# A change to a kernel

A Trainium2 kernel in raw Bass. Each change is traced through the code before it is run; then its result is given, and at the end why.

## The inputs

From the reference program:

~~~python
kernel_name = 'mk_seq_postln_d1_jaxref_r8_d1e1ea'
~~~

The reference program's inputs, by name, type and shape:

~~~text
L0_attn_x: float32 [2, 1024, 256]
L0_attn_wq_w: float32 [256, 256]
L0_attn_wq_b: float32 [256]
L0_attn_wk_w: float32 [64, 256]
L0_attn_wk_b: float32 [64]
L0_attn_wv_w: float32 [64, 256]
L0_attn_wv_b: float32 [64]
L0_attn_cp_w: float32 [256, 256]
L0_attn_cp_b: float32 [256]
L0_ffn_gate_w: float32 [16, 256]
L0_ffn_gate_b: float32 [16]
L0_ffn_w1_shared: float32 [256, 176]
L0_ffn_w2_shared: float32 [176, 256]
L0_ffn_w3_shared: float32 [256, 176]
L0_ffn_w1_routed: float32 [16, 256, 176]
L0_ffn_w2_routed: float32 [16, 176, 256]
L0_ffn_w3_routed: float32 [16, 256, 176]
~~~

## The kernel

This version passes the check below. Parts that the changes do not touch are left out, as marked.

~~~python
from contextlib import ExitStack
import concourse.bass as bass
import numpy as np
from concourse import mybir
F32 = mybir.dt.float32
F32R = mybir.dt.float32r
BF16 = mybir.dt.bfloat16
U16 = mybir.dt.uint16
U32 = mybir.dt.uint32
ALU = mybir.AluOpType
ACT = mybir.ActivationFunctionType
AX_X = mybir.AxisListType.X
P = 128
B, T, C = 2, 1024, 256
NH, G = 16, 4
NKV = NH // G
HD = C // NH
KVW = NKV * HD
KC = C // P
TT = T // P
HALF = 512
NHALF = T // HALF
TH = HALF // P
NE, HID, TOPK = 16, 176, 4
# ... lines 25 to 31 left out
GROUPS = B * T // HALF
PROBROWS = 3 * NE
PAIRS = ((0, 0), (0, 1), (0, 2), (1, 0), (1, 1), (2, 0))
ROWS = len(PAIRS) * HD
MROWS = 2
QROWS = ROWS + MROWS
NSLOT = 3
# ... lines 39 to 45 stand in the diff
REG = B * T + P
META = 3 * TOPK
ROW = C + META
NTILE = 2 * -(-(B * T * TOPK // P + NE) // 2)
NRP = NTILE // 2
NSHP = NT // 2
# ... lines 52 to 54 left out
FAR = B * T * TOPK
NXS, NYS, NSEL, AHEAD = 3, 2, 6, 3
NSCAT = 8
HEADGROUPS = [(b, q, g) for b in range(B) for q in range(NHALF) for g in range(NKV)]
NK = len(HEADGROUPS)
def max_units(q):
    if q:
        return [(i, (h,), c, HALF, c0) for i in range(TH, TT) for h in range(G) for c0, c in ((0, HALF), (HALF, (i + 1) * P - HALF))]
    units = [(0, (0, 1, 2, 3), P, P, 0)] + [(1, (h, h + 1), 2 * P, 2 * P, 0) for h in (0, 2)]
    units += [(i, (h,), (i + 1) * P, HALF, 0) for i in (2, 3) for h in range(G)]
    return units
# ... lines 66 to 75 stand in the diff
def rows_items(b, q):
    items = []
    for s in range(TH + 3):
        for lag, name in ((0, "yT"), (1, "cp"), (2, "ln"), (3, "x1T")):
            if 0 <= s - lag < TH:
                items.append((name, b, q * TH + s - lag))
    items += [("gate", b, q), ("route", b, q), ("rank", b, q)]
    return items + ([("list", 0)] if (b, q) == (B - 1, NHALF - 2) else [])
S_KINDS = ("proj", "v", "smax", "mrow", "norm", "cp", "gate", "rank", "list")
T_KINDS = ("wT", "xT", "st", "yT", "x1T")
STEPS = [(k, n) for k, (_, q, _) in enumerate(HEADGROUPS) for n in range(len(exp_steps(q)))]
# ... lines 87 to 90 left out
def span(kind, item):
    if kind == "xT":
        return 0.44, 0.48, 0
    if kind == "proj":
# ... lines 95 to 97 left out
    if kind == "smax":
        q = HEADGROUPS[item[1]][1]
        i, heads, n, _, c0 = max_units(q)[item[2]]
        extra = 0.7 if item[2] == len(max_units(q)) - 1 else 0
        return len(heads) * (n / 2400 + (0.062 if c0 + n == (i + 1) * P else 0.009)), 0, (len(heads) * n + 65) / 960 + extra
    if kind == "mrow":
        return 0.15, 0, 0.3
    if kind in ("st", "pv"):
        n = HALF - exp_steps(HEADGROUPS[item[1]][1])[item[2]][1]
# ... lines 107 to 113 stand in the diff
    return ("st", k, len(exp_steps(HEADGROUPS[k][1])) - 1, G - 1)
def weight_units():
    after = {("wA", 0, 3): [("evac", 0)]}
    units = [("wA", 3 * c, min(3 * c + 3, NX)) for c in range(6)]
    units += [("wB", 3 * c, min(3 * c + 3, NX)) for c in range(6)]
    units += [("wU", e) for e in range(10)]
    projected = [("split", B - 1, m, half) for m in range(KC + 1) for half in range(NHALF)] + [("v", B - 1), ("wT", 3)]
    after[("wB", 0, 3)] = projected
    after[("wU", 1)] = [("kload", B - 1, half) for half in range(NHALF)]
    after[("wU", 2)] = [("pv", NK // B - 1, len(exp_steps(1)) - 1)]
    after[("wU", 5)] = [("qload", s) for s in range(NK // 2)]
# ... lines 125 to 134 stand in the diff
        need = []
        if kind == "proj":
            _, b, m, half = item
            need = [("xT", b, KC - 1, half), ("wT", 1)]
            if b:
                need += [("kload", b - 1, half), ("qload", 2 * half), ("qload", 2 * half + 1)]
        elif kind == "v":
            need = [("xT", item[1], KC - 1, NHALF - 1), ("wT", 2)]
        elif kind == "xT" and item[1]:
            need = [("v", item[1] - 1), ("proj", item[1] - 1, KC, 1)]
        elif kind == "split":
            need = [("proj",) + item[1:]]
        elif kind == "kload":
            need = [("split", item[1], 0, item[2])]
            if item[1:] == (0, 0):
                need.append(("split", 0, 1, 0))
        elif kind == "qload":
            s = item[1]
            b, q, g = HEADGROUPS[2 * s]
            need = [("split", b, 1 + g // 2, q)]
            if s >= NSLOT:
                last = 2 * (s - NSLOT) + 1
                need.append(("st", last, len(exp_steps(HEADGROUPS[last][1])) - 1, G - 1))
# ... lines 158 to 163 stand in the diff
                need.append(("mrow", item[1] - 1))
        elif kind == "st":
            _, k, n, h = item
            need = [("mrow", k)]
            step = STEP_NO[(k, n)]
            if step >= NPROB:
                need.append(("pv",) + STEPS[step - NPROB])
        elif kind == "pv":
            _, k, n = item
            need = [("st", k, n, G - 1), ("v", HEADGROUPS[k][0])]
            if n == 0 and k:
                need.append(("evac", k - 1))
        elif kind == "evac":
            need = [("pv", item[1], len(exp_steps(HEADGROUPS[item[1]][1])) - 1)]
            if item[1] >= 2:
                need.append(("norm", item[1] - 2))
        elif kind == "norm":
            need = [("evac", item[1])]
            b, q, _ = HEADGROUPS[item[1]]
            if b:
                need.append(("yT", b - 1, q * TH + TH - 1))
        elif kind == "yT":
            _, b, i = item
            need = [("norm", (b * NHALF + i // TH) * NKV + NKV - 1)]
        elif kind == "cp":
            need = [("yT",) + item[1:], ("wT", 3)]
        elif kind == "ln":
            need = [("cp",) + item[1:]]
        elif kind == "x1T":
            need = [("ln",) + item[1:]]
        elif kind == "gate":
            need = [("x1T", item[1], item[2] * TH + TH - 1)]
        elif kind == "route":
            need = [("gate",) + item[1:]]
        elif kind == "rank":
            need = [("route",) + item[1:]]
        elif kind == "list":
            need = [("rank", B - 1, NHALF - 2)]
# ... lines 202 to 223 left out
    def put(item):
# ... lines 225 to 239 left out
        if kind in ("split", "cp") or kind == "st" and item[3] == G - 1 and exp_steps(HEADGROUPS[item[1]][1])[item[2]][2]:
# ... lines 241 to 248 left out
        elif kind in ("kload", "qload"):
            clock["sp"] = end = t if item == ("qload", 0) else t + 0.65 * len(PAIRS)
            end += LAND
        elif kind == "mrow":
            clock["sp"] = max(clock["sp"], end) + 0.65
            end = clock["sp"] + LAND - 0.65
        elif kind in ("ln", "gate"):
            clock["sp"] = max(clock["sp"], end) + 0.65
        done[item] = end
        seq.append(item)
        if kind == "rank":
            scatters.extend((end, ("scat",) + item[1:] + (n,)) for n in range(TH * TOPK))
    def scatter():
        at_, item = scatters.pop(0)
        seq.append(item)
        clock["pool"] = max(clock["pool"], at_) + 1.05
    def behind(last):
        busy = clock["pe"]
        if background and (last or clock["sp"] <= busy and len(parts) < 3
                           and all(done.get(n, busy + 1.0) <= busy for n in background[0][1])):
            u = background.pop(0)[0]
            if u == ("wB", 0, 3):
                clock["pool"] = max(clock["pool"], clock["pe"]) + 3.7
                seq.append(("wzero",))
            clock["sp"] = max(clock["sp"], clock["pe"]) + (2.6 if u[0] == "wB" else 1.3)
            seq.append(("wload",) + u)
            parts.append((clock["sp"] + LAND_W, u))
        if lows and (last or lows[0][0] <= busy and clock["dve"] <= busy + 0.3):
            u = lows.pop(0)[1]
# ... lines 278 to 285 stand in the diff
                lows.append((clock["act"] + HOP, u))
            else:
                clock["pool"] = max(clock["pool"], clock["act"]) + 1.7
            seq.append(("wsplit",) + u)
        if scatters and (last or max(scatters[0][0], clock["pool"]) <= busy + 1.0):
            scatter()
    exps = [("st", k, n, h) for k, n in STEPS for h in range(G)]
    pvs = [("pv", k, n) for k, n in STEPS]
    loads = []
    for s in range(NK // 2):
        b, q, g = HEADGROUPS[2 * s]
        if g == 0:
            loads.append(("kload", b, q))
# ... lines 299 to 316 stand in the diff
        found = []
        for rank, stream in enumerate(streams):
            if at[rank] == len(stream):
                continue
            item = stream[at[rank]]
# ... lines 322 to 324 left out
            wait = max(0.0, t - clock["pe"])
            for engine, kinds in (("act", ("split", "evac")), ("dve", ("ln", "route"))):
                if item[0] in kinds:
                    wait = max(0.0, ready(item) - max(clock[engine], clock["pe"]))
            if stream is ahead and at[-1] < len(exps) and clock["dve"] - clock["pe"] > pace:
                wait = max(wait, 0.3)
            found.append((wait if wait > 0.05 else 0.0, rank))
        return sorted(found)
    def take(rank):
        item = streams[rank][at[rank]]
        at[rank] += 1
        put(item)
        for e, busy in enumerate(span(item[0], item)):
            left[e] -= busy
        behind(False)
    def kept():
        return (dict(clock), {k: list(v[-4:]) for k, v in rings.items()}, len(seq), list(at), list(left),
                [list(v) for v in (background, parts, lows, scatters)])
    def back(state):
        clock.update(state[0])
        for k, v in state[1].items():
            rings[k][:] = v
        for item in seq[state[2]:]:
# ... lines 348 to 364 left out
    while True:
# ... lines 366 to 370 left out
        if len(near) > 1:
            best = min(((reach(c[1], far), c) for c in near))[1]
        take(best[1])
    while background or parts or lows or scatters:
# ... lines 375 to 377 left out
def rows_steps():
    b, q = B - 1, NHALF - 1
    steps = []
    for s in range(TH + 3):
        steps.append([(name, b, q * TH + s - lag) for lag, name in ((0, "yT"), (1, "cp"), (2, "ln"), (3, "x1T"))
# ... lines 383 to 385 left out
SEQ = plan()
# ... lines 387 to 393 left out
S_NO, T_NO = count(*S_KINDS), count(*T_KINDS)
BEFORE_LATE = {"S": sum(i[0] in S_KINDS for i in SEQ), "T": sum(i[0] in T_KINDS for i in SEQ)}
PV_NO, EVAC_NO = count("pv"), count("evac")
PROJ_NO, CP_NO, LN_NO = count("proj"), count("cp"), count("ln")
SEL_NO = {item: n + 1 for n, item in enumerate(
    i for i in SEQ if i[0] == "st" and i[3] == G - 1 and exp_steps(HEADGROUPS[i[1]][1])[i[2]][2])}
# ... lines 400 to 406 stand in the diff
AORDER = [u for u in WORDER if u[0] != "wB"]
BORDER = [u for u in WORDER if u[0] == "wB"]
def attention_moe(nc, x, wq_w, wq_b, wk_w, wk_b, wv_w, wv_b, cp_w, cp_b, gate_w, gate_b,
                  w1_shared, w2_shared, w3_shared, w1_routed, w2_routed, w3_routed,
                  rot_q, rot_k, expert_of, iota_e, out):
    xs_dram = nc.dram_tensor("xs_scratch", (NX * REG, ROW), F32, kind="Internal").ap()
    y4_dram = nc.dram_tensor("y4_scratch", (FAR, C), F32, kind="Internal").ap()
    ctx = ExitStack()
    with ctx:
        def sem(name):
            return ctx.enter_context(nc.semaphore(name))
# ... lines 418 to 420 left out
        def sb(name, shape, dt=F32):
            width = 2 if dt is BF16 else 4
            size = -(-int(np.prod(shape[1:])) * width // 32) * 32
# ... lines 424 to 431 left out
        ones_b = sb("ones_b", [P, P], BF16)
# ... lines 433 to 437 left out
        gb_b = sb("gb_b", [P, NE])
        iota_b = sb("iota_b", [P, NE])
        regb = sb("regb", [P, NE])
        m128 = sb("m128", [P, NE])
        one16 = sb("one16", [P, NE])
        base = sb("base", [P, NE])
# ... lines 444 to 494 left out
        weights = place[0]
        wB = sb("wB", [P, NX, C], F32R)
# ... lines 497 to 509 left out
        wq_n = sb("wq_n", [P, KC, C])
        wk_n = sb("wk_n", [KVW, C])
# ... lines 512 to 514 left out
        rq = sb("rq", [P, KC, P])
        rk = sb("rk", [KVW, KVW])
        bq_n = sb("bq_n", [P, KC])
        bk_n = sb("bk_n", [KVW, 1])
# ... lines 519 to 524 left out
        xT = sb("xT", [P, KC, T])
        rest = sb("rest", [P, NREST, HALF])
        kp = sb("kp", [KVW, 3, T], BF16)
        KS = [sb("KS0", [QROWS, NKV, T], BF16)]
        V = [sb("V0", [P, TT, NKV, 2 * HD])]
        wU_at = weights + NX * C * 4
# ... lines 531 to 534 left out
        KS.append(sb("KS1", [QROWS, NKV, T], BF16))
        V.append(sb("V1", [P, TT, NKV, 2 * HD]))
        y = [sb(f"y{i}", [P, TH, C]) for i in range(2)]
        O = sb("O", [P, 2, HALF])
        yT = sb("yT", [P, 2, KC, P])
# ... lines 540 to 551 left out
        psG = pb("psG", [P, 2, 2, P], F32, moe)
        psR2 = pb("psR2", [P, HALF], F32, moe)
        psY = pb("psY", [P, 2, HALF], F32, moe)
        moe.close()
        att = ExitStack()
        psS = pb("psS", [P, 4, HALF], F32, att)
# ... lines 558 to 569 stand in the diff
        s_T = sem("s_T")
        s_Tfree = sem("s_Tfree")
        s_part1 = sem("s_part1")
        s_part2 = sem("s_part2")
        s_part3 = sem("s_part3")
        s_kload = [[sem(f"s_kload{b}_{h}") for h in range(NHALF)] for b in range(B)]
# ... lines 576 to 646 left out
        def loads_of(u):
            return {"wA": 2 if u[1] == 0 else 1, "wB": 4 if u[1] == 0 else 2, "wU": 2}[u[0]]
        @block.sync
        def _(sp):
            def xload(b, half):
                t0 = b * T + half * HALF
# ... lines 653 to 670 stand in the diff
            def queries_part(s, part):
                b, q, g = HEADGROUPS[2 * s]
                m = g // 2
                sp.wait_ge((s_part1, s_part2, s_part3)[part], PROJ_NO[("proj", b, 1 + m, q)])
                for a, pair in enumerate(PAIRS):
                    if pair[0] == part:
                        sp.dma_start(QS[a * HD:(a + 1) * HD, QAT[s % NSLOT], :, :],
                                     qp[:, m, part, q * HALF:(q + 1) * HALF]).then_inc(s_qload[s % NSLOT], 16)
            def load_weights(u):
# ... lines 680 to 688 left out
                if u[0] == "wA":
                    parts = [(wA_raw[:, :, 1, :], slice(0, KA))]
                else:
                    parts = [(wB_raw[0:KB, :, :], slice(KA, HID)), (wB_raw[KB2:KB2 + KB, :, :], slice(KA, HID))]
                for to, rows in parts:
                    if lo == 0:
                        sp.dma_start(to[:, 0, :], w2_shared[rows, :]).then_inc(s, 16)
                    e0 = max(lo, 1)
                    sp.dma_start(to[:, e0:hi, :],
                                 w2_routed[e0 - 1:hi - 1, rows, :].rearrange("e h d -> h e d")).then_inc(s, 16)
            def freed(u):
                if u == ("wB", 0, 3):
                    sp.wait_ge(s_wzero, 1)
                    sp.wait_ge(s_part3, len(PROJ_NO))
                    sp.wait_ge(s_Sfree, max(S_NO[("v", B - 1)], S_NO[("proj", B - 1, KC, 1)]))
                    sp.wait_ge(s_Tfree, T_NO[("wT", 3)])
                elif u == ("wU", 1):
                    for half in range(NHALF):
                        sp.wait_ge(s_kload[B - 1][half], 16 * len(PAIRS))
                elif u == ("wU", 2):
                    sp.wait_ge(s_pv, PV_NO[("pv", NK // B - 1, len(exp_steps(1)) - 1)])
# ... lines 710 to 712 left out
                elif u in (("wU", 7), ("wU", 9)):
                    last = 11 if u[1] == 7 else 13
                    sp.wait_ge(s_pv, PV_NO[("pv", last, len(exp_steps(HEADGROUPS[last][1])) - 1)])
            def run(item):
# ... lines 717 to 723 left out
                elif kind == "qload":
                    s = item[1]
                    if s >= NSLOT:
                        last = 2 * (s - NSLOT) + 1
                        sp.wait_ge(s_T, T_NO[("st", last, len(exp_steps(HEADGROUPS[last][1])) - 1, G - 1)])
# ... lines 729 to 734 left out
                    if s == 3:
                        sp.wait_ge(s_const, CONSTS)
                        sp.dma_start(xs_dram[NE * REG:NE * REG + NE * P, :].rearrange("(m p) c -> p m c", p=P),
                                     padrow[:, :].unsqueeze(1).to_broadcast([P, NE, ROW])).then_inc(s_pad, 16)
# ... lines 739 to 755 left out
            def pads(e0):
                if e0 == 0:
                    sp.wait_ge(s_bi, 1)
                _, rows = nc.values_load_multi_w_load_instructions(
# ... lines 760 to 768 left out
            for n in range(NRP):
# ... lines 770 to 773 left out
                if n % 2 == 0:
                    _, rows = nc.values_load_multi_w_load_instructions(
# ... lines 776 to 780 left out
                for t in range(2):
                    sp.dma_start(xs[:, n % NXS, t, :], xs_dram[bass.ds(rows[2 * (n % 2) + t], P), :]).then_inc(s_xs[n % NXS], 16)
# ... lines 783 to 797 left out
        def _(pool):
            chain = [0]
            def link(ins):
                chain[0] += 1
                ins.then_inc(s_pool, 1)
                pool.wait_ge(s_pool, chain[0])
            for m in (ident, ident_b, mask_b, padrow):
                nc.gpsimd.memset(m[:, :], 0.0).then_inc(s_const, 1)
            for m in (tri_b, ones_b):
                nc.gpsimd.memset(m[:, :], 1.0).then_inc(s_const, 1)
            pool.wait_ge(s_const, 6)
            for m in (ident, ident_b):
                nc.gpsimd.affine_select(out=m[:, :], in_=m[:, :], compare_op=ALU.not_equal, fill=1.0, base=0,
                                        pattern=[[-1, P]], channel_multiplier=1).then_inc(s_const, 1)
            nc.gpsimd.affine_select(out=mask_b[:, :], in_=mask_b[:, :], compare_op=ALU.is_ge, fill=NEG, base=0,
                                    pattern=[[-1, P]], channel_multiplier=1).then_inc(s_const, 1)
            nc.gpsimd.affine_select(out=tri_b[:, :], in_=tri_b[:, :], compare_op=ALU.is_ge, fill=0.0, base=-1,
                                    pattern=[[1, P]], channel_multiplier=-1).then_inc(s_const, 1)
            nc.gpsimd.memset(eps_pow[:, :], -0.5).then_inc(s_const, 1)
            nc.gpsimd.memset(padrow[:, ID], -1.0).then_inc(s_const, 1)
            pool.dma_start(cp_n[:, :, :], cp_w.rearrange("(m p) c -> p m c", p=P)).then_inc(s_wload2, 16)
            pool.dma_start(cpb_b[:, :], cp_b.partition_broadcast(P)).then_inc(s_wload2, 16)
            pool.dma_start(gb_b[:, :], gate_b.partition_broadcast(P)).then_inc(s_wload2, 16)
            pool.dma_start(iota_b[:, :], iota_e.partition_broadcast(P)).then_inc(s_wload2, 16)
            nc.gpsimd.iota(x1row[:, :, DT], pattern=[[P * TOPK, NT], [1, TOPK]], base=-FAR, channel_multiplier=TOPK,
                           allow_small_or_imprecise_dtypes=True).then_inc(s_const, 1)
            nc.gpsimd.iota(jcol[:, :], pattern=[[0, 1]], base=0, channel_multiplier=1,
# ... lines 825 to 830 stand in the diff
                if n == 0:
                    pool.wait_ge(s_slot, h + 1)
                    pool.wait_ge(s_const, CONSTS)
                nc.gpsimd.indirect_dma_start(
                    xs_dram, bass.IndirectOffsetOnAxis(ap=slotu[:, h, i, k:k + 1], axis=0),
                    x1row[:, tile_of(b, q * TH + i), :], None, bounds_check=NX * REG - 1,
                    oob_is_err=False).then_inc(s_scat[h], 16)
            def run(item):
                kind = item[0]
                if kind == "split":
                    _, b, m, half = item
                    n = PROJ_NO[("proj", b, m, half)] - 1
                    rows = KVW if m == 0 else P
                    part = (kp if m == 0 else qp[:, m - 1, :, :])[:, :, half * HALF:(half + 1) * HALF]
                    pool.wait_ge(s_part2, n + 1)
                    nc.gpsimd.tensor_tensor(part[:, 2, :], rest[0:rows, n % NREST, :], part[:, 1, :], ALU.subtract).then_inc(s_part3, 1)
                elif kind == "norm":
                    b, i = divmod(item[1], NHALF * NKV)
                    if item[1] == 0:
                        pool.wait_ge(s_wload2, 16 * WLOADS2)
                    if i == 0:
                        pool.wait_ge(s_T, T_NO[("xT", b, KC - 1, NHALF - 1)])
                    row = x1[:, tile_of(b, i), :]
                    nc.gpsimd.tensor_tensor(row, row, cpb_b[:, :], ALU.add).then_inc(s_res, 1)
                elif item in SEL_NO:
                    _, k, n, _ = item
                    pool.wait_ge(s_Tfree, T_NO[item])
# ... lines 858 to 864 left out
                elif kind == "wzero":
                    pool.wait_ge(s_part3, len(PROJ_NO))
                    pool.wait_ge(s_Sfree, max(S_NO[("v", B - 1)], S_NO[("proj", B - 1, KC, 1)]))
# ... lines 868 to 883 left out
            def choose(n):
# ... lines 885 to 889 left out
                link(nc.gpsimd.tensor_tensor(prs[:, j, :, :, :], xs[:, n % NXS, :, C + TOPK:ROW].rearrange("p t (a k) -> p t a k", a=2),
                                             eqs[:, j, :, :].unsqueeze(2).to_broadcast([P, 2, 2, TOPK]), ALU.mult))
                for k in (2, 1):
                    link(nc.gpsimd.tensor_tensor(prs[:, j, :, :, 0:k], prs[:, j, :, :, 0:k], prs[:, j, :, :, k:2 * k], ALU.add))
                nc.gpsimd.tensor_scalar(dst[:, j, :], prs[:, j, :, 1, 0], float(FAR), None, ALU.add).then_inc(s_sel, 1)
# ... lines 895 to 901 left out
            for n in range(NSCAT):
                scatter_rows(B - 1, NHALF - 1, n)
            for n in range(AHEAD):
                choose(n)
            for n in range(NRP):
                if n + AHEAD < NRP:
                    choose(n + AHEAD)
                send(n)
                if NSCAT + n < TH * TOPK:
                    scatter_rows(B - 1, NHALF - 1, NSCAT + n)
            for n in range(NSHP):
                pool.wait_ge(s_var2, n + 1)
# ... lines 914 to 922 stand in the diff
                kind = item[0]
                if kind in T_KINDS:
                    ps = psR2 if item in LATE else psT[:, (T_NO[item] - 1) % 3, :]
                if kind == "st":
                    _, k, n, h = item
                    c0 = exp_steps(HEADGROUPS[k][1])[n][1]
# ... lines 929 to 931 left out
                    act.wait_ge(s_T, T_NO[item])
                    nc.scalar.activation(prob[:, step % NPROB, h, 0:HALF - c0], ps[:, 0:HALF - c0], ACT.Exp).then_inc(s_Tfree, 1)
                elif kind == "evac":
                    k = item[1]
                    if k >= 2:
                        act.wait_ge(s_S, S_NO[("norm", k - 2)])
                    act.wait_ge(s_pv, PV_NO[("pv", k, len(exp_steps(HEADGROUPS[k][1])) - 1)])
                    nc.scalar.copy(O[:, k % 2, :], psO[:, :]).then_inc(s_evac, 1)
                elif kind == "wT":
                    act.wait_ge(s_T, T_NO[item])
                    if item[1] == 0:
                        nc.scalar.copy(wqT[:, :, :], ps.rearrange("p (k o) -> p k o", k=KC)).then_inc(s_Tfree, 1)
                    elif item[1] == 1:
# ... lines 945 to 947 left out
                        nc.scalar.copy(bk[:, :], ps[0:KVW, o + KC:o + KC + 1]).then_inc(s_Tfree, 1)
                        act.wait_ge(s_Tfree, T_NO[item])
                    elif item[1] == 2:
                        o = KC * KVW
                        nc.scalar.copy(wvT[:, :, :], ps[:, 0:o].rearrange("p (k o) -> p k o", k=KC)).then_inc(s_bias, 1)
                        nc.scalar.copy(gwT[:, :, :], ps[:, o:o + KC * NE].rearrange("p (k o) -> p k o", k=KC)).then_inc(s_Tfree, 1)
                    else:
                        nc.scalar.copy(cpT[:, :, :], ps.rearrange("p (k o) -> p k o", k=KC)).then_inc(s_Tfree, 1)
                elif kind == "xT":
                    _, b, k, half = item
                    if b and (k, half) == (0, 0):
                        act.wait_ge(s_S, max(S_NO[("v", b - 1)], S_NO[("proj", b - 1, KC, 1)]))
                    act.wait_ge(s_T, T_NO[item])
                    nc.scalar.copy(xT[:, k, half * HALF:(half + 1) * HALF], ps).then_inc(s_Tfree, 1)
                elif kind == "proj":
                    _, b, m, half = item
                    rows = KVW if m == 0 else P
# ... lines 965 to 975 left out
                elif kind == "split":
                    _, b, m, half = item
                    n = PROJ_NO[("proj", b, m, half)] - 1
                    rows = KVW if m == 0 else P
                    part = (kp if m == 0 else qp[:, m - 1, :, :])[:, :, half * HALF:(half + 1) * HALF]
                    act.wait_ge(s_Sfree, S_NO[("proj", b, m, half)])
                    nc.scalar.copy(part[:, 1, :], rest[0:rows, n % NREST, :]).then_inc(s_part2, 1)
                elif kind == "yT":
                    act.wait_ge(s_T, T_NO[item])
                    nc.scalar.copy(yT[:, item[2] % 2, :, :], ps[:, 0:C].rearrange("p (k t) -> p k t", k=KC)).then_inc(s_Tfree, 1)
                elif kind == "x1T":
# ... lines 987 to 990 left out
                    act.wait_ge(s_T, T_NO[item])
                    nc.scalar.copy(x1T[:, :, (i % TH) * P:(i % TH + 1) * P],
                                   ps[:, 0:C].rearrange("p (k t) -> p k t", k=KC)).then_inc(s_Tfree, 1)
# ... lines 994 to 997 left out
                elif kind == "wsplit":
                    u = item[1:]
                    act.wait_ge(s_w[u], 16 * loads_of(u))
                    if u[0] == "wB":
# ... lines 1002 to 1004 left out
                        nc.scalar.copy(wB[0:KB2, u[1]:u[2], :], wB_raw[0:KB2, u[1]:u[2], :]).then_inc(s_whi, 1)
# ... lines 1006 to 1070 left out
                    nc.scalar.activation(row, sum_bank(n) if t else row, ACT.Identity, scale=rs2[:, n, t:t + 1],
                                         bias=sh2[:, n, t:t + 1]).then_inc(s_norm2, 1)
        @block.vector
        def _(dve):
            chain = [0]
            def link(ins):
# ... lines 1077 to 1092 stand in the diff
                    dve.wait_ge(s_S, S_NO[item])
# ... lines 1094 to 1099 stand in the diff
                    rows = KVW if m == 0 else P
                    part = (kp if m == 0 else qp[:, m - 1, :, :])[:, :, half * HALF:(half + 1) * HALF]
                    bias = bk[:, 0:1] if m == 0 else bq[:, m - 1:m]
                    dve.wait_ge(s_part1, n + 1)
                    if n >= NREST:
                        dve.wait_ge(s_part3, n - NREST + 1)
                    nc.vector.scalar_tensor_tensor(out=rest[0:rows, n % NREST, :], in0=ps[0:rows, 0:HALF], scalar=bias,
                                                   in1=part[:, 0, :], op0=ALU.add, op1=ALU.subtract).then_inc(s_Sfree, 1)
                elif kind == "v":
                    b = item[1]
                    nc.vector.tensor_tensor(V[b][:, :, :, 0:HD], ps[:, 0:HALF].rearrange("p (i v d) -> p i v d", i=TT, v=NKV),
                                            bv_b[:, :].rearrange("p (v d) -> p v d", v=NKV).unsqueeze(1)
                                            .to_broadcast([P, TT, NKV, HD]), ALU.add).then_inc(s_Sfree, 1)
                elif kind == "smax":
                    _, k, n = item
                    q = HEADGROUPS[k][1]
                    i, heads, cols, dist, c0 = max_units(q)[n]
# ... lines 1117 to 1121 left out
                    if n == len(max_units(q)) - 1:
# ... lines 1123 to 1126 left out
                        link(nc.vector.tensor_scalar(M2[:, 0, :], mx, -1.0, None, ALU.mult))
                        nc.vector.scalar_tensor_tensor(out=M2[:, 1, :], in0=mx, scalar=-1.0, in1=M2[:, 0, :],
                                                       op0=ALU.mult, op1=ALU.subtract).then_inc(s_m2, 1)
# ... lines 1130 to 1134 left out
                elif kind == "norm":
                    k = item[1]
                    b, q, g = HEADGROUPS[k]
                    if g == 0 and k >= 2 * NKV:
                        dve.wait_ge(s_T, T_NO[("yT", b - 1, q * TH + TH - 1)])
                    if k:
                        dve.wait_ge(s_Sfree, S_NO[("norm", k - 1)])
# ... lines 1142 to 1144 left out
                    nc.vector.tensor_tensor(y[q][:, :, g * KVW:(g + 1) * KVW].rearrange("p i (h d) -> p i h d", h=G),
                                            ps[:, :, :, 0:HD], rc4.to_broadcast([P, TH, G, HD]), ALU.mult).then_inc(s_Sfree, 1)
                elif kind == "cp":
# ... lines 1148 to 1152 left out
                    nc.vector.tensor_tensor(r[:, n % 3, :], ps[:, 0:C], x1[:, tile_of(b, i), :], ALU.add).then_inc(s_Sfree, 1)
# ... lines 1154 to 1156 left out
                    nc.vector.tensor_scalar(ve1[:, n % 3, :], mv1[:, n % 3, 1:2], EPS, None, ALU.add).then_inc(s_var, 1)
                elif kind == "ln":
# ... lines 1159 to 1161 left out
                    nc.vector.tensor_scalar(x1[:, tile_of(b, i), :], r[:, n % 3, :], mv1[:, n % 3, 0:1], rs1[:, n % 3, 0:1],
                                            ALU.subtract, ALU.mult).then_inc(s_x1, 1)
                elif kind == "gate":
                    nc.vector.tensor_copy(lg[:, :, :], ps[:, 0:TH * NE].rearrange("p (i e) -> p i e", i=TH)).then_inc(s_Sfree, 1)
                elif kind == "route":
# ... lines 1167 to 1185 left out
                    with nc.allow_low_precision("0 or 1 and their sums below 2, exact in bf16"):
                        nc.vector.tensor_reduce(out=pick[:, :, :], in_=hit[:, :, :, :].rearrange("p i k e -> p i e k"),
                                                op=ALU.add, axis=AX_X).then_inc(s_pick, 1)
# ... lines 1189 to 1192 left out
                elif kind == "rank":
# ... lines 1194 to 1197 left out
                    nc.vector.tensor_tensor(base[:, :], ps[:, TH * NE:TH * NE + NE], base[:, :], ALU.add).then_inc(s_Sfree, 1)
# ... lines 1199 to 1216 left out
            def tile_list(item):
                rest_of = item in LATE
                dve.wait_ge(s_Sfree, S_NO[item])
                if rest_of:
                    nc.vector.tensor_copy(BI[:, :], base[0:1, :]).then_inc(s_bi, 1)
# ... lines 1222 to 1243 left out
                nc.vector.tensor_copy(rep[:, 1, :], er[:, 3:4].to_broadcast([P, P])).then_inc(s_rep, 1)
# ... lines 1245 to 1256 left out
            def product(m):
# ... lines 1258 to 1260 left out
                nc.vector.tensor_tensor(z[:, :, :], h1[:, :, :], psH[:, :, HID:2 * HID], ALU.mult).then_inc(s_z, 1)
# ... lines 1262 to 1285 left out
            def scaled(m):
                dve.wait_ge(s_down, m + 1)
                if shared(m):
# ... lines 1289 to 1292 left out
                    for t, s in enumerate((s_y0, s_y1)):
                        row = x1[:, 2 * n + t, :]
                        nc.vector.scalar_tensor_tensor(out=row, in0=psY[:, t, 0:C], scalar=0.5, in1=row,
                                                       op0=ALU.mult, op1=ALU.add).then_inc(s, 1)
# ... lines 1297 to 1301 left out
                nc.vector.tensor_scalar(ys[:, n % NYS, 1, :], psY[:, 1, 0:C], prs[:, n % NSEL, 1, 0, 0:1], None,
                                        ALU.mult).then_inc(s_y1, 1)
# ... lines 1304 to 1326 left out
            def token_sums(n):
                i = 2 * n
                dve.wait_ge(s_y4a[n], 16)
                link(nc.vector.tensor_tensor(y4[:, i, 0:2, :], y4[:, i, 0:2, :], y4[:, i, 2:4, :], ALU.add))
                link(nc.vector.tensor_tensor(y4[:, i, 0, :], y4[:, i, 0, :], y4[:, i, 1, :], ALU.add))
                link(nc.vector.tensor_tensor(x1[:, i, :], x1[:, i, :], y4[:, i, 0, :], ALU.add))
# ... lines 1333 to 1339 left out
                nc.vector.tensor_scalar(ve2[:, n, :], mv2[:, n, :, 1], EPS, None, ALU.add).then_inc(s_var2, 1)
            def shifts(n):
                dve.wait_ge(s_rstd2, n + 1)
                nc.vector.scalar_tensor_tensor(out=sh2[:, n, :], in0=mv2[:, n, :, 0], scalar=-1.0, in1=rs2[:, n, :],
                                               op0=ALU.mult, op1=ALU.mult).then_inc(s_shift, 1)
            dve.wait_ge(s_y0, NPAIR)
            dve.wait_ge(s_y1, NPAIR)
            for n in range(NSHP):
                token_sums(n)
                if n:
                    shifts(n - 1)
            shifts(NSHP - 1)
# ... lines 1352 to 1358 stand in the diff
                    ps = psR if kind in S_KINDS else psR2
                    if kind in S_KINDS:
                        pe.wait_ge(s_Sfree, S_NO[item] - 1)
                    else:
                        pe.wait_ge(s_Tfree, T_NO[item] - 1)
                elif kind in S_KINDS:
                    if S_NO[item] > 4:
                        pe.wait_ge(s_Sfree, S_NO[item] - 4)
                    ps = psS[:, (S_NO[item] - 1) % 4, :]
                elif kind in T_KINDS:
                    if T_NO[item] > 3:
                        pe.wait_ge(s_Tfree, T_NO[item] - 3)
                    ps = psT[:, (T_NO[item] - 1) % 3, :]
                if kind == "st":
                    _, k, n, h = item
                    b, q, g = HEADGROUPS[k]
# ... lines 1375 to 1377 left out
                    mm(ps[:, 0:HALF - c0], KS[b][:, g, j * P:(j + 1) * P],
                       QS[:, QAT[(k // 2) % NSLOT], g % 2 * G + h, c0:HALF], start=True, stop=True).then_inc(s_T, 1)
                elif kind == "pv":
                    _, k, n = item
                    b, q, g = HEADGROUPS[k]
# ... lines 1383 to 1388 left out
                    else:
                        pe.wait_ge(s_Tfree, T_NO[st])
# ... lines 1391 to 1395 left out
                elif kind == "smax":
                    _, k, n = item
                    b, q, g = HEADGROUPS[k]
                    i, heads, cols, dist, c0 = max_units(q)[n]
# ... lines 1400 to 1404 left out
                    for e, h in enumerate(heads):
                        last = mm(ps[:, e * dist:e * dist + cols],
                                  QS[0:ROWS, QAT[(k // 2) % NSLOT], g % 2 * G + h, (i - TH * q) * P:(i - TH * q + 1) * P],
                                  KS[b][0:ROWS, g, c0:c0 + cols], start=True, stop=not masked)
                        if masked:
                            d = e * dist + cols - P
                            last = mm(ps[:, d:d + P], ident_b[:, :], mask_b[:, :], start=False, stop=True)
                    last.then_inc(s_S, 1)
                elif kind == "mrow":
# ... lines 1414 to 1416 left out
                elif kind == "norm":
                    k = item[1]
                    pe.wait_ge(s_evac, k + 1)
                    for i in range(TH):
                        last = nc.tensor.transpose(ps[:, i * P:(i + 1) * P], O[:, k % 2, i * P:(i + 1) * P], ident[:, :])
                    last.then_inc(s_S, 1)
# ... lines 1423 to 1434 stand in the diff
                            mm(ps[:, o + m:o + m + 1], rq[:, m, :], bq_n[:, m:m + 1], start=True, stop=True)
                        last = mm(ps[0:KVW, o + KC:o + KC + 1], rk[:, :], bk_n[:, :], start=True, stop=True)
                    elif item[1] == 2:
                        pe.wait_ge(s_wload1, 16 * WLOADS1)
                        for k in range(KC):
# ... lines 1440 to 1442 left out
                    else:
                        pe.wait_ge(s_wload2, 16 * WLOADS2)
# ... lines 1445 to 1449 left out
                elif kind == "xT":
                    _, b, k, half = item
                    pe.wait_ge(s_x[b][half], 16)
                    for i in range(TH):
                        last = nc.tensor.transpose(ps[:, i * P:(i + 1) * P],
                                                   x1[:, tile_of(b, half * TH + i), k * P:(k + 1) * P], ident[:, :])
                    last.then_inc(s_T, 1)
                elif kind == "proj":
# ... lines 1458 to 1464 stand in the diff
                    last.then_inc(s_S, 1)
                elif kind == "v":
                    pe.wait_ge(s_Tfree, T_NO[("xT", item[1], KC - 1, NHALF - 1)])
                    if item[1] == 0:
                        pe.wait_ge(s_Tfree, T_NO[("wT", 2)])
                    for i in range(TT):
                        for k in range(KC):
                            last = mm(ps[:, i * KVW:(i + 1) * KVW], xT[:, k, i * P:(i + 1) * P], wvT[:, k, :],
                                      start=(k == 0), stop=(k == KC - 1))
                    last.then_inc(s_S, 1)
                elif kind == "yT":
                    _, b, i = item
                    k = (b * NHALF + i // TH) * NKV + NKV - 1
                    pe.wait_ge(s_Sfree, S_NO[("norm", k)])
# ... lines 1479 to 1481 left out
                elif kind == "cp":
                    _, b, i = item
                    pe.wait_ge(s_Tfree, max(T_NO[("yT", b, i)], T_NO[("wT", 3)]))
                    for k in range(KC):
                        last = mm(ps[:, 0:C], yT[:, i % 2, k, :], cpT[:, k, :], start=(k == 0), stop=(k == KC - 1))
# ... lines 1487 to 1494 left out
                elif kind == "gate":
                    _, b, q = item
                    pe.wait_ge(s_Tfree, T_NO[("x1T", b, q * TH + TH - 1)])
# ... lines 1498 to 1521 left out
            pe.wait_ge(s_Tfree, BEFORE_LATE["T"])
            pe.wait_ge(s_evac, NK)
# ... lines 1524 to 1541 left out
            def up(m):
# ... lines 1543 to 1561 left out
                for t in range(2):
                    e = expert(m, t)
                    parts = [(a, k, n) for a, n in ((xh, 0), (xh, 1), (xl, 0)) for k in range(KC)]
# ... lines 1565 to 1616 left out
    half = HD // 2
# ... lines 1618 to 1632 left out
def kernel(**inputs):
# ... lines 1634 to 1639 left out
    for name, a in [(n, _np.ascontiguousarray(inputs[n])) for n in _INS] + shape_constants():
# ... lines 1641 to 1643 left out
        args.append(nc.dram_tensor(f"in_{name}_dram", a.shape, _mybir.dt.from_np(a.dtype), kind="ExternalInput").ap())
    args.append(nc.dram_tensor("out_0_dram", (B * T, C), _mybir.dt.float32, kind="ExternalOutput").ap())
# ... lines 1646 to 1648 left out
~~~

## The check

Each version is built for the chip and then run in the instruction-level simulator with its race detector on. The run must end, and the outputs must be finite and agree with the reference within bounds. A version can fail by a data race, a semaphore race, a deadlock, NaN or inf, wrong values, a read of memory that it has not written, or a refusal by the build. The simulator fills memory that was never written with NaN and refuses most reads of bytes that still belong to an earlier tile.

## Change 1, to the kernel above

~~~diff
--- before.py
+++ after.py
@@ -39,7 +39,8 @@
 NPROB = 3
 assert NHALF * NKV == TT
 NREST = 4
-WLOADS, WLOADS1, WLOADS2 = 7, 3, 4
+WLOADQ, WLOADK, WLOADS1, WLOADS2 = 2, 5, 3, 4
+WARM = 9
 NT = B * TT
 NX = NE + 1
 KA, KB, KB2 = P, HID - P, 64
@@ -66,10 +67,9 @@
 def exp_steps(q):
     return [(j, max(0, P * (j - TH * q)), j >= TH * q) for j in range(TH * (q + 1))]
 def first_items(b):
-    items = [("xT", b, k, 0) for k in range(KC)] + [("proj", b, 0, 0), ("proj", b, 1, 0)]
-    items += [("xT", b, k, 1) for k in range(KC)]
-    if b == 0:
-        items = [("wT", 0), ("wT", 1)] + items + [("wT", 2)]
+    weights = [("wT", 0), ("wT", 1)] if b == 0 else []
+    items = [("xT", b, k, 0) for k in range(KC)] + weights + [("proj", b, 0, 0), ("proj", b, 1, 0)]
+    items += [("xT", b, k, 1) for k in range(KC)] + ([("wT", 2)] if b == 0 else [])
     return items + [("v", b), ("proj", b, 2, 0)]
 def later_items(b):
     return [("proj", b, m, 1) for m in range(KC + 1)] + ([("wT", 3)] if b == 0 else [])
@@ -107,7 +107,7 @@
         return (n / 2400 + 0.003, n / 1200 + 0.05, 0) if kind == "st" else (n / 600 + 0.145, 0, 0)
     if kind == "rank":
         return 0.5, 0, 1.6 if item[1:] != (B - 1, NHALF - 2) else 5.6
-    return {"wT": (1.5, 0.7, 0), "split": (0, 0.51, 0), "evac": (0, 0.48, 0), "norm": (0.44, 0, 0.65), "yT": (0.22, 0.27, 0),
+    return {"wT": (1.0, 0.6, 0), "split": (0, 0.51, 0), "evac": (0, 0.48, 0), "norm": (0.44, 0, 0.65), "yT": (0.22, 0.27, 0),
             "cp": (0.86, 0, 1.2), "ln": (0, 0, 0.35), "x1T": (0.22, 0.27, 0), "gate": (1.76, 0, 0.25),
             "route": (0, 0.26, 3.4), "list": (0.25, 0, 0.75), "kload": (0, 0, 0), "qload": (0, 0, 0)}[kind]
 def last_exp(k):
@@ -125,10 +125,10 @@
     after[("wU", 7)] = [("pv", 11, len(exp_steps(HEADGROUPS[11][1])) - 1)]
     after[("wU", 9)] = [("pv", 13, len(exp_steps(HEADGROUPS[13][1])) - 1)]
     return [(u, after.get(u, [])) for u in units]
-def plan(pace=6.0, far=4.0, slack=0.2, width=3):
+def plan(pace=4.0, far=3.0, slack=0.2, width=4):
     seq, done = [], {}
     background, parts, lows, scatters = weight_units(), [], [], []
-    clock = {"pe": 8.0, "act": 8.0, "dve": 10.0, "sp": 8.0, "pool": 8.0}
+    clock = {"pe": 5.5, "act": 6.0, "dve": 5.0, "sp": 4.0, "pool": 10.0}
     rings = {"T": [], "S": []}
     def ready(item):
         kind = item[0]
@@ -158,6 +158,8 @@
         elif kind == "smax":
             b, q, _ = HEADGROUPS[item[1]]
             need = [("kload", b, q), ("qload", item[1] // 2)]
+            if item[1] and item[2] == len(max_units(q)) - 1:
+                need.append(("mrow", item[1] - 1))
         elif kind == "mrow":
             need = [("smax", item[1], len(max_units(HEADGROUPS[item[1]][1])) - 1)]
             if item[1]:
@@ -278,8 +280,8 @@
             clock["dve"] = max(clock["dve"], busy) + 1.43
             seq.append(("wlow",) + u)
         if parts and not (parts[0][1][0] == "wB" and lows) and (
-                last or parts[0][0] <= busy and clock["act"] <= busy + 0.3
-                and (parts[0][1][0] == "wB" or clock["pool"] <= busy)):
+                last or parts[0][0] <= busy and clock["act"] <= busy + 1.2
+                and (parts[0][1][0] == "wB" or clock["pool"] <= busy + 0.8)):
             u = parts.pop(0)[1]
             clock["act"] = max(clock["act"], busy) + (1.6 if u[0] == "wB" else 0.8)
             if u[0] == "wB":
@@ -299,18 +301,17 @@
         loads.append(("qload", s))
     ahead = first_items(0)
     for k in range(NK):
-        if k == 2:
-            ahead += later_items(0)
-        ahead += [("smax", k, n) for n in range(len(max_units(HEADGROUPS[k][1])))] + [("mrow", k)]
-    prep = first_items(1) + later_items(1)
+        ahead += [("smax", k, n) for n in range(len(max_units(HEADGROUPS[k][1])))]
+    prep = later_items(0) + first_items(1) + later_items(1)
     splits = [("split",) + i[1:] for i in ahead + prep if i[0] == "proj"]
     evacs = [("evac", k) for k in range(NK)]
+    mrows = [("mrow", k) for k in range(NK)]
     norms, rows = [], []
     for k, (b, q, g) in enumerate(HEADGROUPS):
         norms.append(("norm", k))
         if g == NKV - 1:
             rows += rows_items(b, q) if k < NK - 1 else []
-    streams = [splits, loads, evacs, ahead, pvs, norms, rows, prep, exps]
+    streams = [splits, loads, evacs, mrows, ahead, pvs, norms, rows, prep, exps]
     at = [0] * len(streams)
     left = [sum(span(i[0], i)[e] for stream in streams for i in stream) for e in range(3)]
     def choices():
@@ -400,7 +401,8 @@
 LASTCP, LASTGATE = ("cp", B - 1, TT - 1), ("gate", B - 1, NHALF - 1)
 LAST_AT = {0: LASTU[0:2], 1: LASTU[2:4], 3: LASTU[4:6], 4: LASTU[6:]}
 BASE, TOP = 16512, 229344
-CONSTS = 15
+CONSTS, MASKS = 15, 10
+ONES_PAIR = 1.00194549560546875
 QAT = (1, 2, 0)
 BOUNDED = "counted on the chip from 16 experts and 80 tiles"
 WORDER = [i[1:] for i in SEQ if i[0] == "wsplit"]
@@ -558,12 +560,13 @@
         psT = pb("psT", [P, 3, HALF], F32, att)
         psO = pb("psO", [P, HALF], F32, att)
         att.close()
-        s_wload = sem("s_wload")
+        s_wq = sem("s_wq")
+        s_wk = sem("s_wk")
         s_wload1 = sem("s_wload1")
         s_const = sem("s_const")
         s_wload2 = sem("s_wload2")
         s_bias = sem("s_bias")
-        s_ones = sem("s_ones")
+        s_ones = [sem(f"s_ones{b}") for b in range(B)]
         s_x = [[sem(f"s_xload{b}_{h}") for h in range(NHALF)] for b in range(B)]
         s_S = sem("s_S")
         s_Sfree = sem("s_Sfree")
@@ -653,18 +656,17 @@
                 i0 = b * TT + half * TH
                 sp.dma_start(x1[:, i0:i0 + TH, :],
                              x[t0:t0 + HALF, :].rearrange("(i p) c -> p i c", p=P)).then_inc(s_x[b][half], 16)
-            sp.dma_start(wq_n[:, :, :], wq_w.rearrange("(m p) c -> p m c", p=P)).then_inc(s_wload, 16)
-            sp.dma_start(rq[:, :, :], rot_q.rearrange("(m p) c -> p m c", p=P)).then_inc(s_wload, 16)
             xload(0, 0)
-            for m in range(KC):
-                sp.dma_start(bq_n[:, m:m + 1], wq_b[m * P:(m + 1) * P].rearrange("(p a) -> p a", a=1)).then_inc(s_wload, 16)
+            sp.dma_start(bk_n[:, :], wk_b.rearrange("(p a) -> p a", a=1)).then_inc(s_wk, 16)
+            sp.dma_start(wq_n[:, :, :], wq_w.rearrange("(m p) c -> p m c", p=P)).then_inc(s_wq, 16)
+            sp.dma_start(rq[:, :, :], rot_q.rearrange("(m p) c -> p m c", p=P)).then_inc(s_wq, 16)
             xload(0, 1)
             sp.dma_start(wv_n[:, :], wv_w).then_inc(s_wload1, 16)
             def keys_part(b, half, part):
                 c = slice(half * HALF, (half + 1) * HALF)
                 sp.wait_ge((s_part1, s_part2, s_part3)[part], PROJ_NO[("proj", b, 0, half)])
                 if (part, half) == (0, 0):
-                    sp.wait_ge(s_ones, b + 1)
+                    sp.wait_ge(s_ones[b], 2)
                 for a, pair in enumerate(PAIRS):
                     if pair[1] == part:
                         sp.dma_start(KS[b][a * HD:(a + 1) * HD, :, c], kp[:, part, c]).then_inc(s_kload[b][half], 16)
@@ -825,6 +827,8 @@
                            allow_small_or_imprecise_dtypes=True).then_inc(s_const, 1)
             nc.gpsimd.iota(j128[:, :], pattern=[[0, 1]], base=0, channel_multiplier=P,
                            allow_small_or_imprecise_dtypes=True).then_inc(s_const, 1)
+            nc.gpsimd.memset(KS[1][:, :, :].bitcast(F32), ONES_PAIR).then_inc(s_ones[1], 1)
+            nc.gpsimd.memset(V[1][:, :, :, HD:2 * HD], 1.0).then_inc(s_ones[1], 1)
             def scatter_rows(b, q, n):
                 h = b * NHALF + q
                 i, k = divmod(n, TOPK)
@@ -914,9 +918,10 @@
                 nc.gpsimd.tensor_tensor(rs2[:, n, :], ve2[:, n, :], eps_pow[:, 0:2], ALU.pow).then_inc(s_rstd2, 1)
         @block.scalar
         def _(act):
-            act.dma_start(wk_n[:, :], wk_w).then_inc(s_wload, 16)
-            act.dma_start(rk[:, :], rot_k).then_inc(s_wload, 16)
-            act.dma_start(bk_n[:, :], wk_b.rearrange("(p a) -> p a", a=1)).then_inc(s_wload, 16)
+            for m in range(KC):
+                act.dma_start(bq_n[:, m:m + 1], wq_b[m * P:(m + 1) * P].rearrange("(p a) -> p a", a=1)).then_inc(s_wk, 16)
+            act.dma_start(wk_n[:, :], wk_w).then_inc(s_wk, 16)
+            act.dma_start(rk[:, :], rot_k).then_inc(s_wk, 16)
             act.dma_start(gw_n[:, :], gate_w).then_inc(s_wload1, 16)
             act.dma_start(bv_b[:, :], wv_b.partition_broadcast(P)).then_inc(s_wload1, 16)
             def run(item):
@@ -1077,16 +1082,10 @@
                 chain[0] += 1
                 ins.then_inc(s_dve, 1)
                 dve.wait_ge(s_dve, chain[0])
-            for b in range(B):
-                nc.vector.memset(KS[b][:, :, :], 1.0).then_inc(s_ones, 1)
-                link(nc.vector.memset(V[b][:, :, :, HD:2 * HD], 1.0))
+            nc.vector.memset(KS[0][:, :, :].bitcast(F32), ONES_PAIR).then_inc(s_ones[0], 1)
+            nc.vector.memset(V[0][:, :, :, HD:2 * HD], 1.0).then_inc(s_ones[0], 1)
             nc.vector.memset(one16[:, :], 1.0)
             nc.vector.memset(nu[:, :], 0.0)
-            dve.wait_ge(s_wload2, 16 * WLOADS2)
-            nc.vector.tensor_scalar(m128[:, :], iota_b[:, :], float(P), None, ALU.mult)
-            nc.vector.tensor_scalar(base[:, :], iota_b[:, :], float(REG), None, ALU.mult)
-            nc.vector.tensor_scalar(regb[:, :], iota_b[:, :], float(REG), None, ALU.mult)
-            link(nc.vector.tensor_scalar(gb_b[:, :], gb_b[:, :], 0.5, None, ALU.add))
             def run(item):
                 kind = item[0]
                 if kind in S_KINDS:
@@ -1094,6 +1093,14 @@
                     ps = psR if item in LATE else psS[:, (S_NO[item] - 1) % 4, :]
                 if item == ("v", 0):
                     dve.wait_ge(s_wload1, 16 * WLOADS1)
+                    dve.wait_ge(s_ones[0], 2)
+                    dve.wait_ge(s_wload2, 16 * WLOADS2)
+                    nc.vector.tensor_scalar(m128[:, :], iota_b[:, :], float(P), None, ALU.mult)
+                    nc.vector.tensor_scalar(base[:, :], iota_b[:, :], float(REG), None, ALU.mult)
+                    nc.vector.tensor_scalar(regb[:, :], iota_b[:, :], float(REG), None, ALU.mult)
+                    link(nc.vector.tensor_scalar(gb_b[:, :], gb_b[:, :], 0.5, None, ALU.add))
+                elif item == ("v", 1):
+                    dve.wait_ge(s_ones[1], 2)
                 if kind == "proj":
                     _, b, m, half = item
                     n = PROJ_NO[item] - 1
@@ -1352,7 +1359,10 @@
         @block.tensor
         def _(pe):
             mm = nc.tensor.matmul
-            pe.wait_ge(s_const, CONSTS)
+            pe.wait_ge(s_const, 6)
+            for n in range(WARM):
+                mm(psS[:, 0, :], ones_b[:, :], ones_b[:, :].unsqueeze(1).to_broadcast([P, HALF // P, P]), start=True, stop=True)
+            pe.wait_ge(s_const, MASKS)
             def run(item):
                 kind = item[0]
                 if item in LATE and kind in S_KINDS + T_KINDS:
@@ -1423,12 +1433,13 @@
                 elif kind == "wT":
                     o = KC * KVW
                     if item[1] == 0:
-                        pe.wait_ge(s_wload, 16 * WLOADS)
+                        pe.wait_ge(s_wq, 16 * WLOADQ)
                         for k in range(KC):
                             for m in range(KC):
                                 last = mm(ps[:, k * C + m * P:k * C + (m + 1) * P], wq_n[:, m, k * P:(k + 1) * P],
                                           rq[:, m, :], start=True, stop=True)
                     elif item[1] == 1:
+                        pe.wait_ge(s_wk, 16 * WLOADK)
                         for k in range(KC):
                             mm(ps[:, k * KVW:(k + 1) * KVW], wk_n[:, k * P:(k + 1) * P], rk[:, :], start=True, stop=True)
                         for m in range(KC):
@@ -1458,7 +1469,7 @@
                     _, b, m, half = item
                     rows = KVW if m == 0 else P
                     wT = wkT if m == 0 else wqT[:, :, (m - 1) * P:m * P]
-                    pe.wait_ge(s_Tfree, T_NO[("xT", b, KC - 1, half)])
+                    pe.wait_ge(s_Tfree, max(T_NO[("xT", b, KC - 1, half)], T_NO[("wT", 1)]))
                     for k in range(KC):
                         last = mm(ps[0:rows, 0:HALF], wT[:, k, :],
                                   xT[:, k, half * HALF:(half + 1) * HALF], start=(k == 0), stop=(k == KC - 1))
~~~

### Trace

1. The diff, in order.
 - Constants: WLOADQ 2, WLOADK 5, WARM 9, MASKS 10, ONES_PAIR.
 - `first_items`: xT of half 0 comes before wT 0 and 1. Span, clocks, pace, far, width and the `busy` thresholds are retuned.
 - `ready`: the last smax unit needs `mrow` k-1. mrow gets its own stream, and later_items(0) moves to prep.
 - `s_wload` splits into `s_wq` and `s_wk`; `s_ones` becomes a pair.
 - SP and ACT loads are reordered. `keys_part` waits `s_ones[b]` at 2.
 - Pool fills KS[1] and V[1]; DVE fills KS[0] and V[0]. KS is filled through an F32 bitcast.
 - DVE scaling of iota_b and the addition of 0.5 to gb_b move to ("v", 0); ("v", 1) waits `s_ones[1]`.
 - PE gets nine warm matmuls in psS bank 0 and lower constant waits. wT 0 and 1 wait `s_wq` and `s_wk`; proj waits also for wT 1.

2. Load counts. `s_wq`: `wq_n` and `rq`, 2 x 16 = 32, and PE waits 16*2. `s_wk`: `bk_n` from SP, two `bq_n` columns, `wk_n` and `rk` from ACT, 5 x 16 = 80, and PE waits 16*5. Each wait is for the full total, so partial completions cannot meet it. wT 1 also reads `rq`, and the earlier wT 0 on the same queue waited for it. `s_wload1` still has wv_n, gw_n and bv_b, three. All agree.

3. Does PE read a constant too early? Pool's first six instructions (ident, ident_b, mask_b, padrow, tri_b, ones_b) each add 1, and Pool itself waits for 6 before adding more, so 6 means exactly these; ones_b is among them. Then two affine_selects on ident and ident_b, one on mask_b, one on tri_b bring 10 = MASKS, and these are all the matrices the transposes and smax masks need. Two memsets and three iotas bring 15 = CONSTS. The warm operand is [128, 4, 128] by broadcast, 512 columns, which is one bank of 512 fp32. The result in bank 0 is overwritten by a later `start=True` matmul on the same PE, and the Trainium skill's TensorE page states that matmuls complete in program order. Closed.

4. Reordered T items. T_NO becomes xT(0,0,0), xT(0,1,0), then wT 0 and wT 1, subject to the plan. Can proj read wqT or wkT before ACT writes them? The old wait on xT alone would no longer cover it, but the line is `max(T_NO[("xT", b, KC - 1, half)], T_NO[("wT", 1)])`, and `s_Tfree` is counted in T order. bk and bq come from the wT 1 evacuation too, and DVE's proj follows the PE proj through `s_S`. For b = 1 the maximum is the xT number. Closed.

5. Moved DVE block. one16 and nu are followed later by the linked gb_b operation in ("v", 0). The base, m128, regb and gb_b writes now sit before the v addition and after `s_wload2` at 64; their readers are the route and rank items of later rows, which come after v in the plan's dependencies. Pool issues the four wload2 DMAs in its preamble without depending on DVE, so the new wait inside v cannot close a cycle. Closed.

6. Ones and their owners. `s_ones[0]` gets two DVE increments, `s_ones[1]` two Pool increments; waits are for 2. SP waits before the first keys load for each b, so the fill of all QROWS precedes the six HD-row loads. V ones: DVE waits `s_ones[b]` before `("v", b)` and PE's pv needs v. Both halves of the pairing are ordered. The placement of KS1 and V1 is unchanged by the diff.

7. mrow as a separate stream. Could the last smax unit of k overwrite M2 before mrow k-1 read it? The plan now lists `("mrow", item[1] - 1)` as a need of the last unit, so PE order has mrow k-1 first. On DVE the guard is the printed `dve.wait_ge(s_S, S_NO[item])`, which stands before the M2 writes and counts mrow k-1. No cycle appears: mrow k needs smax k and mrow k-1 only.

8. What does the fill put in KS? Operand: KS is bf16 [98, 4, 1024]; its F32 view is [98, 4, 512], each word holding two bf16 elements. Two bf16 ones are bits 0x3F80 and 0x3F80, the word 0x3F803F80. Its fp32 value has exponent 0 and mantissa 0x3F80 = 16256, so 1 + 16256/8388608 = 1 + 127/65536 = 1.0019378662109375. The code has `ONES_PAIR = 1.00194549560546875`. Its fraction times 65536 is 0.00194549560546875 * 65536 = 127.5, so the mantissa is 16320 = 0x3FC0 and the word is 0x3F803FC0. The low half, 0x3FC0, is bf16 1.5; the high half is 1.0. It is exactly representable in fp32, so no rounding repairs it.

9. Who reads those elements? The keys loads overwrite rows 0 to ROWS-1 (six HD blocks of 16, rows 0 to 95). Rows 96 and 97 keep the fill. smax uses `KS[b][0:ROWS, ...]` and does not see them. The st matmul uses `KS[b][:, g, j * P:(j + 1) * P]` against all QROWS of QS, whose last two rows carry the negated maximum as M2's two parts (`-mx`, and the remainder). So with tokens 0, 1, 2, ... the factors are 1.5, 1.0, 1.5, 1.0: a key at an even position gets s - 1.5m, at an odd one s - m. Middle tile j = 3 and last j = 7 start at multiples of 128, so the alternation is the same; KS[0] and KS[1] use the same constant.

10. Does a common factor cancel it? The denominator comes from the ones columns of V, correct at 1.0, and sums the same weights. An even key's weight is multiplied by exp(-0.5m) relative to an odd one, and a ratio between keys does not cancel unless m is 0. Only query 0, which sees one key, is unharmed. The numbers stay finite for moderate m. The distorted attention then enters x1, the gate and the top-4 routing, so outputs shift beyond rounding and some tokens may change expert. How far depends on the size of the scores, which the printed lines do not give.

11. Weighing. Synchronisation, counts and banks traced here close. The fill constant is wrong on every schedule, in data read by every st matmul, and nothing makes it NaN or unread. The forecast is finite wrong values, with small doubt left for very small scores and for the left-out lines.

Verdict before the run: it gives wrong values (chance of passing: 5 in 100).

### Result

The version produced NaN or inf.

~~~text
NonfiniteError: dt.float32@psT_set:[[1536, 128], [1, 512]]_acted has 1 nonfinite elements, 0.00152587890625%
~~~

## Trying a fix

Step 8 found it: `ONES_PAIR` is word 0x3F803FC0, so even keys get s - 1.5m. `psT` has rows of 1536 words; the activation over 512 columns gave 1 nonfinite element in 65536 (0.0015%): likely `ACT.Exp` overflowing where m is very negative. The word must be 0x3F803F80.

~~~diff
--- before.py
+++ after.py
@@ -403,5 +403,5 @@
 BASE, TOP = 16512, 229344
 CONSTS, MASKS = 15, 10
-ONES_PAIR = 1.00194549560546875
+ONES_PAIR = 1.0019378662109375
 QAT = (1, 2, 0)
 BOUNDED = "counted on the chip from 16 experts and 80 tiles"
~~~

The new constant is 1 + 127/65536, exact in fp32 with mantissa 0x3F80, so both halves of every word are bf16 1.0. Rows 96 and 97 of `KS[0]` and `KS[1]` then weight both parts of the maximum equally, as before the change. No count, space or order moves. The run may have stopped before later phases, so a fault in the retuned plan or the moved vector block could still show; the trace found none. Chance of passing: 89 in 100.

The patched version passed the check.

The run confirms that with this constant the check passes and the nonfinite element is gone; it does not show which key and query overflowed, and the patched version was not run on a chip. That rows 96 and 97 of `QS` hold the two parts of `M2` is read from `MROWS`, `QROWS` and the `M2` lines; the lines that load them are left out. The patch cures the fault. It gives up nothing of the change, neither the F32 fill nor any overlap, and both fills take the same constant, so no other printed place needs mending.

## Why change 1 failed

The rule is that a fill through `.bitcast(F32)` writes the word's bits unconverted, so both 16-bit halves must be the wanted bf16 value; it comes from the code's arithmetic. Before the change, `nc.vector.memset(KS[b][:, :, :], 1.0)` wrote each bf16 element as 1.0, so no packed word had to be right.

Step 10 left the sign of m open. Where m is negative, an even key's exponent gains 0.5|m|, and ACT runs `ACT.Exp` before any division. The likely place of the overflow is a diagonal element not yet masked: `max_units` takes the maximum over causal keys only, while Pool's selection waits for the exp (`s_Tfree, T_NO[item]`), so s may exceed m there.

By the code's arithmetic a chip would get the same wrong factors, hence wrong attention weights; not run.

The trace in hindsight. Steps 8 and 9 found the real cause and their numbers stand. Step 10 went wrong on the symptom: "The numbers stay finite for moderate m." It assumed the size of m and weighed only the ratio between keys after normalisation. Its own factor exp(-0.5m) grows when m is negative, and no step followed that sign through `ACT.Exp`.

Nor did any step ask which elements are exponentiated before masking. The printed code shows both halves: the maximum spans causal columns, `(i + 1) * P` wide with `mask_b` added, while the `st` matmul carries no mask. So s - m is not bounded by 0 there, and the extra 0.5|m| can use up the room left.

Step 11 therefore forecast "finite wrong values" without a bound. Its words "nothing makes it NaN or unread" hold for the fill itself, but not for what the exp makes of it. The size of the scores is not printed, so overflow could be seen as possible, not certain.

To carry over. When a fill packs two bf16 values into one fp32 constant, decode the word's bits. If a wrong half scales a maximum subtracted before an exp, follow a negative maximum and the still unmasked elements through the exp before forecasting finite errors.
